# Residual graph propagation: adjacency matmul over ReLU layer-normalised features, blended with h

A Trainium2 kernel in raw Bass, and a series of changes to it. Each change is traced through the code, then its result is given.

The kernel adds to x 0.9 times adj @ relu(layernorm(x)) and 0.1 times `L0_gnn_h`, working on 256 pieces of adj of 2048 columns each. The sync engine loads pieces into six `raw` slots. The scalar engine writes a high part `a_hi`, the vector engine writes the remainder `a_lo`, both in three slots, and the tensor engine accumulates three products per segment in eight PSUM banks, after a first block done directly in fp32. Pieces 0 to 127 serve eight output chunks at once, and pieces 128 to 255 serve one chunk after another. Layer statistics, scaling and the high and low parts of h are made unit by unit, the first before the main loops and the rest at pieces fixed by schedule tables, and finished chunks are combined with `residual` and stored. Order between engines comes from counting semaphores such as `hi_ready`, `lo_ready`, `piece_used`, `h_full_ready` and `finished_ready`.

## The reference

~~~python
import numpy as np
import jax
import jax.numpy as jnp
def _softmax(x, axis=-1):
    return jax.nn.softmax(x, axis=axis)
def _gelu(x):
    return jax.nn.gelu(x, approximate=True)
def _silu(x):
    return jax.nn.silu(x)
def _sigmoid(x):
    return jax.nn.sigmoid(x)
def _layernorm(x, axis=-1, eps=1e-05):
    m = jnp.mean(x, axis=axis, keepdims=True)
    v = jnp.var(x, axis=axis, keepdims=True)
    return (x - m) / jnp.sqrt(v + eps)
def _scatter_add(tgt, idx, src, axis=0):
    return tgt.at[idx].add(src)
def _segment_sum(src, seg, n):
    return jax.ops.segment_sum(src, seg, n)
kernel_name = 'mk_adj_preln_d1_adj_r2_30725a'
def setup_inputs(seed: int=0):
    np.random.seed(seed)
    _w = jnp.asarray
    def _rec_inputs():
        import jax
        import jax.numpy as jnp
        _gk = jax.random.key(seed)
        x = -0.0005207 + 1.001 * jax.random.normal(jax.random.fold_in(_gk, 1), (8192, 128), jnp.float32)
        _a = jax.random.bernoulli(jax.random.fold_in(_gk, 2), 0.00195312, (8192, 8192))
        _a = jnp.logical_or(_a, jnp.swapaxes(_a, -1, -2))
        _a = jnp.logical_or(_a, jnp.eye(8192, dtype=bool))
        _af = _a.astype(jnp.float32)
        _af = _af * jax.random.uniform(jax.random.fold_in(_gk, 3), (8192, 8192), jnp.float32, 0.05, 1)
        adj = _af
        return (x, adj)
    x, adj = _rec_inputs()
    def _L0_gnn_setup():
        import jax, jax.numpy as jnp
        import numpy as np
        ALPHA = 0.1
        N, F = (8192, 128)
        key = jax.random.key(seed)
        k1, k2, k3 = jax.random.split(key, 3)
        x = jax.random.normal(k1, (N, F), dtype=jnp.float32)
        adj = jax.random.uniform(k2, (N, N), dtype=jnp.float32)
        h = jax.random.normal(k3, (N, F), dtype=jnp.float32)
        return {'x': x, 'adj': adj, 'h': h}
    _L0_gnn_all = _L0_gnn_setup()
    _L0_gnn_in = {k: v for k, v in _L0_gnn_all.items() if k in ('h',)}
    del _L0_gnn_all
    return {'x': x, 'adj': adj, 'L0_gnn_h': _L0_gnn_in['h']}
def reference(x, adj, L0_gnn_h):
    import jax
    import jax.numpy as jnp
    def _L0_gnn_ref(x, adj, h):
        import jax, jax.numpy as jnp
        import numpy as np
        ALPHA = 0.1
        N, F = (8192, 128)
        return (1.0 - ALPHA) * (adj @ x) + ALPHA * h
    h = jnp.maximum(_layernorm(x, axis=-1), 0.0)
    x = x + _L0_gnn_ref(h, adj, L0_gnn_h)
    return x
_drawn_inputs = setup_inputs
def setup_inputs(seed=0):
    import zlib
    import numpy as np
    out = dict(_drawn_inputs(seed))
    spreads = {}
    factors = {'L0_gnn_h': 3.787}
    for name, (base, spread) in spreads.items():
        noise = np.random.default_rng([zlib.crc32(name.encode()), seed]).standard_normal(out[name].shape)
        drawn = base * np.exp(spread * noise) if base else spread * noise
        out[name] = jnp.asarray(drawn.astype(out[name].dtype))
    for name, factor in factors.items():
        out[name] = (out[name] * factor).astype(out[name].dtype)
    return out
~~~

## The kernel

This version passes the check below.

~~~python
from contextlib import ExitStack
import concourse.bass as bass
from concourse import mybir
N, F = 8192, 128
P = 128
BLOCKS = N // P
SEG = 512
CHUNKS = N // SEG
QUAD = 4
PIECE = QUAD * SEG
ALPHA = 0.1
EPS = 1e-5
WIDE = 8
QUADS = WIDE // QUAD
WIDE_PIECES = BLOCKS * QUADS
TALL_PIECES = BLOCKS // QUAD
PIECES = WIDE_PIECES + (CHUNKS - WIDE) * TALL_PIECES
NATIVE = QUADS
RAW_SLOTS, SPLIT_SLOTS = 6, 3
EARLY, EARLY_LOW = 24, 6
PARTS = {_q: 2 for _q in range(EARLY)}
LOW_PARTS = {_q: 2 for _q in range(EARLY_LOW)}
PART = PIECE // 2
UNIT = 4
UNITS = BLOCKS // UNIT
X_RING, H_RING = 6, 4
GROUPS = [(0, 1), (1, UNIT)] + [(_b, _b + UNIT) for _b in range(UNIT, BLOCKS, UNIT)]
LOAD_X_AT = {4: 1}
STATS_AT, AGGREGATE_AT, SHIFT_AT = {3: list(range(UNIT, 2 * UNIT))}, {3: 2}, {4: 2}
SCALE_AT, HIGH_H_AT, LOW_H_AT = {5: (1, 0), 6: (1, 1)}, {6: 1}, {7: 1}
for _u in range(2, UNITS):
    _d = UNIT * QUADS * _u - 11
    LOAD_X_AT[_d] = _u
    for _k in range(UNIT):
        STATS_AT[_d + _k] = [_u * UNIT + _k]
    AGGREGATE_AT[_d + 4] = SHIFT_AT[_d + 5] = _u + 1
    SCALE_AT[_d + 7], SCALE_AT[_d + 8] = (_u, 0), (_u, 1)
    HIGH_H_AT[_d + 9] = LOW_H_AT[_d + 10] = _u
FINISH = [(0, WIDE_PIECES), (1, WIDE_PIECES + 3)]
for _j in range(1, CHUNKS - WIDE):
    FINISH.append((WIDE + _j - 1, WIDE_PIECES + TALL_PIECES * _j + 1))
    if _j + 1 < WIDE:
        FINISH.append((_j + 1, WIDE_PIECES + TALL_PIECES * _j + 8))
FINISH.append((CHUNKS - 1, PIECES))
FINISH_AT = {at: n for n, (_, at) in enumerate(FINISH)}
TURN_OF = {c: n for n, (c, _) in enumerate(FINISH)}
RES_RING = 8
RES_LOAD_AT, RES_SUM_AT = {}, {}
for _n, (_, _at) in enumerate(FINISH):
    RES_LOAD_AT[44 + 10 * _n if _n < RES_RING else _at - 9] = _n
    RES_SUM_AT[45 + 10 * _n if _n < RES_RING else _at - 8] = _n
WARM_UP = 15
def parts(q):
    n = PARTS.get(q, 1)
    width = PIECE // n
    return [(i, slice(i * width, (i + 1) * width)) for i in range(n)]
def split_through(q, i=None):
    own = PARTS.get(q, 1) if i is None else i + 1
    return sum(PARTS.get(k, 1) for k in range(NATIVE, q)) + own
def low_parts(q):
    n = LOW_PARTS.get(q, 1)
    width = PIECE // n
    return [(i, slice(i * width, (i + 1) * width)) for i in range(n)]
def low_through(q, i=None):
    own = LOW_PARTS.get(q, 1) if i is None else i + 1
    return sum(LOW_PARTS.get(k, 1) for k in range(NATIVE, q)) + own
def part_of(q, seg):
    return seg * PARTS.get(q, 1) // QUAD
def low_part_of(q, seg):
    return seg * LOW_PARTS.get(q, 1) // QUAD
def pieces_of_chunk(c):
    if c < WIDE:
        return WIDE_PIECES - QUADS + c // QUAD + 1
    return WIDE_PIECES + (c - WIDE + 1) * TALL_PIECES
def build(nc, x, adj_early, adj_wide, adj_tall, res, out):
    fp32, fp32r, bf16 = mybir.dt.float32, mybir.dt.float32r, mybir.dt.bfloat16
    ALU = mybir.AluOpType
    ACT = mybir.ActivationFunctionType
    ctx = ExitStack()
    with ctx:
        def sb(name, shape, dt=fp32):
            return ctx.enter_context(nc.sbuf_tensor(name, shape, dt))
        def sem(name):
            return ctx.enter_context(nc.semaphore(name))
        h_hi = sb("h_hi", [P, BLOCKS, F], fp32r)
        h_lo = sb("h_lo", [P, BLOCKS, F], fp32r)
        raw = sb("raw", [P, RAW_SLOTS, PIECE])
        a_hi = sb("a_hi", [P, SPLIT_SLOTS, PIECE], fp32r)
        a_lo = sb("a_lo", [P, SPLIT_SLOTS, PIECE], fp32r)
        x_sb = sb("x_sb", [P, X_RING * UNIT, F])
        h_full = sb("h_full", [P, H_RING * UNIT, F])
        res_sb = sb("res_sb", [P, 2, SEG])
        residual = sb("residual", [P, RES_RING, SEG])
        finished = sb("finished", [P, 2, SEG])
        stats = sb("stats", [P, BLOCKS, 6])
        mean_var = sb("mean_var", [P, BLOCKS, 2])
        var_eps = sb("var_eps", [P, BLOCKS])
        exponent = sb("exponent", [P, UNIT])
        rstd = sb("rstd", [P, BLOCKS])
        shift = sb("shift", [P, BLOCKS])
        warm = sb("warm", [P, SEG // 2], bf16)
        acc = ctx.enter_context(nc.psum_tensor("acc", [P, WIDE, SEG], fp32))
        x_landed = [sem(f"x_landed{n}") for n in range(UNITS + 1)]
        part_landed = [[sem(f"part_landed{s}_{i}") for i in range(2)] for s in range(RAW_SLOTS)]
        raw_landed = [sem(f"raw_landed{s}") for s in range(RAW_SLOTS)]
        res_landed = sem("res_landed")
        stored = [sem(f"stored{s}") for s in range(2)]
        warm_ready = sem("warm_ready")
        exponent_ready = sem("exponent_ready")
        stats_ready = sem("stats_ready")
        mean_var_ready = sem("mean_var_ready")
        var_eps_ready = sem("var_eps_ready")
        rstd_ready = sem("rstd_ready")
        positive_ready = sem("positive_ready")
        scale_ready = sem("scale_ready")
        first_h_ready = sem("first_h_ready")
        h_full_ready = sem("h_full_ready")
        h_hi_ready = sem("h_hi_ready")
        h_lo_ready = sem("h_lo_ready")
        hi_ready = sem("hi_ready")
        lo_ready = sem("lo_ready")
        piece_used = sem("piece_used")
        residual_ready = sem("residual_ready")
        finished_ready = sem("finished_ready")
        def landed_turn(q):
            return sum(1 for k in range(q % RAW_SLOTS, q + 1, RAW_SLOTS) if (k in PARTS) == (q in PARTS))
        def wait_landed(engine, q, i):
            if q in PARTS:
                engine.wait_ge(part_landed[q % RAW_SLOTS][i], 16 * landed_turn(q))
            else:
                engine.wait_ge(raw_landed[q % RAW_SLOTS], 16 * landed_turn(q))
        def in_x(k):
            return k % (X_RING * UNIT)
        def in_h(k):
            return k % (H_RING * UNIT)
        block = ctx.enter_context(nc.Block())
        @block.sync
        def _(sp):
            def load_x(n, a, b):
                if a >= X_RING * UNIT:
                    sp.wait_ge(h_full_ready, a // UNIT - X_RING + 1)
                sp.dma_start(x_sb[:, in_x(a):in_x(a) + b - a, :], x[:, a:b, :]).then_inc(x_landed[n], 16)
            def load_piece(q):
                if q >= RAW_SLOTS + NATIVE:
                    sp.wait_ge(lo_ready, low_through(q - RAW_SLOTS))
                elif q >= RAW_SLOTS:
                    sp.wait_ge(piece_used, q - RAW_SLOTS + 1)
                for i, cols in parts(q):
                    if q in PARTS:
                        source = adj_early[q, i, :, :]
                    elif q < WIDE_PIECES:
                        source = adj_wide[q - EARLY, :, :]
                    else:
                        source = adj_tall[q - WIDE_PIECES, :, :]
                    landed = part_landed[q % RAW_SLOTS][i] if q in PARTS else raw_landed[q % RAW_SLOTS]
                    sp.dma_start(raw[:, q % RAW_SLOTS, cols], source).then_inc(landed, 16)
            def load_residual(n):
                if n:
                    sp.wait_ge(residual_ready, n)
                sp.dma_start(res_sb[:, :, :], res[FINISH[n][0], :, :, :]).then_inc(res_landed, 16)
            def store(n):
                sp.wait_ge(finished_ready, n + 1)
                sp.dma_start(out[FINISH[n][0], :, :], finished[:, n % 2, :]).then_inc(stored[n % 2], 16)
            load_x(0, 0, 1)
            load_piece(0)
            load_x(1, 1, UNIT)
            for q in range(1, PIECES):
                if q in LOAD_X_AT:
                    u = LOAD_X_AT[q]
                    load_x(u + 1, u * UNIT, (u + 1) * UNIT)
                load_piece(q)
                if q in RES_LOAD_AT:
                    load_residual(RES_LOAD_AT[q])
                if q - RAW_SLOTS - 1 in FINISH_AT:
                    store(FINISH_AT[q - RAW_SLOTS - 1])
            last = len(FINISH) - 1
            sp.wait_ge(finished_ready, last + 1)
            sp.dma_start(out[FINISH[last][0], :, 0:SEG // 2],
                         finished[:, last % 2, 0:SEG // 2]).then_inc(stored[last % 2], 16)
            sp.wait_ge(finished_ready, last + 2)
            sp.dma_start(out[FINISH[last][0], :, SEG // 2:SEG],
                         finished[:, last % 2, SEG // 2:SEG]).then_inc(stored[last % 2], 16)
            sp.wait_ge(stored[(last + 1) % 2], 16 * ((last + 1) // 2))
            sp.wait_ge(stored[last % 2], 16 * (last // 2 + 2))
        @block.gpsimd
        def _(pool):
            nc.gpsimd.memset(warm[:, :], 0.0).then_inc(warm_ready, 1)
            nc.gpsimd.memset(exponent[:, :], -0.5).then_inc(exponent_ready, 1)
            pool.wait_ge(exponent_ready, 1)
            for g, (a, b) in enumerate(GROUPS):
                pool.wait_ge(var_eps_ready, g + 1)
                nc.gpsimd.tensor_tensor(rstd[:, a:b], var_eps[:, a:b], exponent[:, 0:b - a],
                                        ALU.pow).then_inc(rstd_ready, 1)
        @block.scalar
        def _(act):
            def scale_h(blocks):
                for k in blocks:
                    last = nc.scalar.activation(h_full[:, in_h(k), :], x_sb[:, in_x(k), :], ACT.Relu,
                                                bias=shift[:, k:k + 1], scale=rstd[:, k:k + 1])
                return last
            def high_h(u):
                act.wait_ge(h_full_ready, u + 1)
                a, at = u * UNIT, in_h(u * UNIT)
                nc.scalar.activation(h_hi[:, a:a + UNIT, :], h_full[:, at:at + UNIT, :],
                                     ACT.Copy).then_inc(h_hi_ready, 1)
            def scale_unit(u, half):
                a = u * UNIT + 2 * half
                if half == 0:
                    g = next(g for g, (first, end) in enumerate(GROUPS) if first <= a < end)
                    act.wait_ge(scale_ready, g)
                    if u >= H_RING:
                        act.wait_ge(h_lo_ready, u - H_RING + 1)
                last = scale_h(range(a, a + 2))
                if half == 1:
                    last.then_inc(h_full_ready, 1)
            act.wait_ge(scale_ready, 1)
            scale_h(range(1, UNIT)).then_inc(h_full_ready, 1)
            act.wait_ge(first_h_ready, 1)
            high_h(0)
            for q in range(NATIVE, PIECES):
                for i, cols in parts(q):
                    wait_landed(act, q, i)
                    if i == 0 and q >= NATIVE + SPLIT_SLOTS:
                        act.wait_ge(piece_used, q - SPLIT_SLOTS + 1)
                    nc.scalar.activation(a_hi[:, q % SPLIT_SLOTS, cols], raw[:, q % RAW_SLOTS, cols],
                                         ACT.Copy).then_inc(hi_ready, 1)
                if q in SCALE_AT:
                    scale_unit(*SCALE_AT[q])
                if q in HIGH_H_AT:
                    high_h(HIGH_H_AT[q])
        @block.vector
        def _(dve):
            def statistics(k):
                return nc.vector.bn_stats(stats[:, k, :], x_sb[:, in_x(k), :])
            def wait_x(k):
                if k % UNIT == 0 and k:
                    dve.wait_ge(x_landed[k // UNIT + 1], 16)
            def aggregate(g):
                a, b = GROUPS[g]
                dve.wait_ge(stats_ready, g + 1)
                for k in range(a, b):
                    last = nc.vector.bn_aggr(mean_var[:, k, :], stats[:, k, :])
                last.then_inc(mean_var_ready, 1)
                dve.wait_ge(mean_var_ready, g + 1)
                nc.vector.tensor_scalar(var_eps[:, a:b], mean_var[:, a:b, 1], EPS, None,
                                        ALU.add).then_inc(var_eps_ready, 1)
            def make_shift(g):
                a, b = GROUPS[g]
                dve.wait_ge(rstd_ready, g + 1)
                nc.vector.scalar_tensor_tensor(out=shift[:, a:b], in0=mean_var[:, a:b, 0], scalar=-1.0,
                                               in1=rstd[:, a:b], op0=ALU.mult,
                                               op1=ALU.mult).then_inc(scale_ready, 1)
            def low_h(u):
                a, at = u * UNIT, in_h(u * UNIT)
                dve.wait_ge(h_hi_ready, u + 1)
                nc.vector.tensor_tensor(h_lo[:, a:a + UNIT, :], h_full[:, at:at + UNIT, :],
                                        h_hi[:, a:a + UNIT, :].bitcast(fp32), ALU.subtract).then_inc(h_lo_ready, 1)
            def low_a(q):
                for i, cols in low_parts(q):
                    dve.wait_ge(hi_ready, split_through(q, i if q in LOW_PARTS else None))
                    if i == 0 and q >= NATIVE + SPLIT_SLOTS:
                        dve.wait_ge(piece_used, q - SPLIT_SLOTS + 1)
                    nc.vector.tensor_tensor(a_lo[:, q % SPLIT_SLOTS, cols], raw[:, q % RAW_SLOTS, cols],
                                            a_hi[:, q % SPLIT_SLOTS, cols].bitcast(fp32),
                                            ALU.subtract).then_inc(lo_ready, 1)
            def add_residual(n):
                dve.wait_ge(res_landed, 16 * (n + 1))
                if n >= RES_RING:
                    dve.wait_ge(finished_ready, n - RES_RING + 1)
                nc.vector.scalar_tensor_tensor(out=residual[:, n % RES_RING, :], in0=res_sb[:, 1, :], scalar=ALPHA,
                                               in1=res_sb[:, 0, :], op0=ALU.mult,
                                               op1=ALU.add).then_inc(residual_ready, 1)
            def finish(n, cols):
                c = FINISH[n][0]
                if cols.start == 0:
                    dve.wait_ge(residual_ready, n + 1)
                    dve.wait_ge(piece_used, pieces_of_chunk(c))
                    if n >= 2:
                        dve.wait_ge(stored[n % 2], 16 * (n // 2))
                nc.vector.scalar_tensor_tensor(out=finished[:, n % 2, cols], in0=acc[:, c % WIDE, cols],
                                               scalar=1.0 - ALPHA, in1=residual[:, n % RES_RING, cols],
                                               op0=ALU.mult, op1=ALU.add).then_inc(finished_ready, 1)
            dve.wait_ge(x_landed[0], 16)
            statistics(0).then_inc(stats_ready, 1)
            aggregate(0)
            nc.vector.tensor_scalar(x_sb[:, 0, :], x_sb[:, 0, :], mean_var[:, 0, 0:1], 0.0, ALU.subtract,
                                    ALU.max).then_inc(positive_ready, 1)
            dve.wait_ge(positive_ready, 1)
            dve.wait_ge(rstd_ready, 1)
            nc.vector.tensor_scalar(h_full[:, 0, :], x_sb[:, 0, :], rstd[:, 0:1], None,
                                    ALU.mult).then_inc(first_h_ready, 1)
            dve.wait_ge(x_landed[1], 16)
            for k in range(1, UNIT):
                last = statistics(k)
            last.then_inc(stats_ready, 1)
            aggregate(1)
            make_shift(1)
            low_h(0)
            for q in range(NATIVE, PIECES):
                low_a(q)
                for k in STATS_AT.get(q, []):
                    wait_x(k)
                    last = statistics(k)
                    if any(k == end - 1 for _, end in GROUPS):
                        last.then_inc(stats_ready, 1)
                if q in AGGREGATE_AT:
                    aggregate(AGGREGATE_AT[q])
                if q in SHIFT_AT:
                    make_shift(SHIFT_AT[q])
                if q in LOW_H_AT:
                    low_h(LOW_H_AT[q])
                if q in FINISH_AT:
                    finish(FINISH_AT[q], slice(0, SEG))
                if q in RES_SUM_AT:
                    add_residual(RES_SUM_AT[q])
            last = len(FINISH) - 1
            finish(last, slice(0, SEG // 2))
            finish(last, slice(SEG // 2, SEG))
        @block.tensor
        def _(pe):
            pe.wait_ge(warm_ready, 1)
            for _ in range(WARM_UP):
                nc.tensor.matmul(acc[:, WIDE - 1, 0:SEG // 2], warm[:, 0:P], warm[:, :], start=True, stop=True)
            pe.wait_ge(first_h_ready, 1)
            for q in range(NATIVE):
                for j in range(QUAD):
                    wait_landed(pe, q, part_of(q, j))
                    last = nc.tensor.matmul(acc[:, q * QUAD + j, :], h_full[:, 0, :],
                                            raw[:, q, j * SEG:(j + 1) * SEG], start=True, stop=False)
                last.then_inc(piece_used, 1)
            for q in range(NATIVE, WIDE_PIECES):
                k, quad, slot = q // QUADS, q % QUADS, q % SPLIT_SLOTS
                fresh = quad == 0 and (k == 1 or k % UNIT == 0)
                if fresh:
                    pe.wait_ge(h_hi_ready, k // UNIT + 1)
                for j in range(QUAD):
                    cols = slice(j * SEG, (j + 1) * SEG)
                    pe.wait_ge(hi_ready, split_through(q, part_of(q, j)))
                    nc.tensor.matmul(acc[:, quad * QUAD + j, :], h_hi[:, k, :], a_hi[:, slot, cols],
                                     start=False, stop=False)
                if fresh:
                    pe.wait_ge(h_lo_ready, k // UNIT + 1)
                for j in range(QUAD):
                    cols = slice(j * SEG, (j + 1) * SEG)
                    nc.tensor.matmul(acc[:, quad * QUAD + j, :], h_lo[:, k, :], a_hi[:, slot, cols],
                                     start=False, stop=False)
                for j in range(QUAD):
                    cols = slice(j * SEG, (j + 1) * SEG)
                    pe.wait_ge(lo_ready, low_through(q, low_part_of(q, j)))
                    last = nc.tensor.matmul(acc[:, quad * QUAD + j, :], h_hi[:, k, :], a_lo[:, slot, cols],
                                            start=False, stop=(k == BLOCKS - 1))
                last.then_inc(piece_used, 1)
            for q in range(WIDE_PIECES, PIECES):
                c, p = WIDE + (q - WIDE_PIECES) // TALL_PIECES, (q - WIDE_PIECES) % TALL_PIECES
                slot, bank = q % SPLIT_SLOTS, acc[:, c % WIDE, :]
                if p == 0:
                    pe.wait_ge(finished_ready, TURN_OF[c % WIDE] + 1)
                pe.wait_ge(hi_ready, split_through(q))
                for b in range(QUAD):
                    k, cols = p * QUAD + b, slice(b * SEG, (b + 1) * SEG)
                    nc.tensor.matmul(bank, h_hi[:, k, :], a_hi[:, slot, cols], start=(k == 0), stop=False)
                    nc.tensor.matmul(bank, h_lo[:, k, :], a_hi[:, slot, cols], start=False, stop=False)
                pe.wait_ge(lo_ready, low_through(q))
                for b in range(QUAD):
                    k, cols = p * QUAD + b, slice(b * SEG, (b + 1) * SEG)
                    last = nc.tensor.matmul(bank, h_hi[:, k, :], a_lo[:, slot, cols], start=False,
                                            stop=(k == BLOCKS - 1))
                last.then_inc(piece_used, 1)
def kernel(x, adj, L0_gnn_h):
    import numpy as np
    import concourse.bacc as bacc
    from concourse.bass_utils import run_bass_kernel_spmd
    x, adj, h0 = np.asarray(x), np.asarray(adj), np.asarray(L0_gnn_h)
    wide = WIDE * SEG
    adj_wide = np.ascontiguousarray(
        adj[:wide].reshape(QUADS, QUAD, SEG, BLOCKS, P).transpose(3, 0, 4, 1, 2)
    ).reshape(WIDE_PIECES, P, PIECE)
    adj_early = np.ascontiguousarray(adj_wide[:EARLY].reshape(EARLY, P, 2, PART).transpose(0, 2, 1, 3))
    adj_tall = np.ascontiguousarray(
        adj[wide:].reshape(CHUNKS - WIDE, SEG, TALL_PIECES, QUAD, P).transpose(0, 2, 4, 3, 1)
    ).reshape(PIECES - WIDE_PIECES, P, PIECE)
    x_t = x.reshape(CHUNKS, SEG, F).transpose(0, 2, 1)
    h0_t = h0.reshape(CHUNKS, SEG, F).transpose(0, 2, 1)
    arrays = {
        "x_dram": np.ascontiguousarray(x.reshape(BLOCKS, P, F).transpose(1, 0, 2)),
        "early_dram": adj_early,
        "wide_dram": np.ascontiguousarray(adj_wide[EARLY:]),
        "tall_dram": adj_tall,
        "res_dram": np.ascontiguousarray(np.stack([x_t, h0_t], axis=2)),
    }
    nc = bacc.Bacc("TRN2", target_bir_lowering=False, num_devices=1)
    ins = [nc.dram_tensor(name, a.shape, mybir.dt.from_np(a.dtype), kind="ExternalInput").ap()
           for name, a in arrays.items()]
    out = nc.dram_tensor("out_dram", (CHUNKS, F, SEG), mybir.dt.float32, kind="ExternalOutput").ap()
    build(nc, *ins, out)
    result = run_bass_kernel_spmd(nc, [arrays], core_ids=[0]).results[0]["out_dram"]
    return np.ascontiguousarray(result.reshape(CHUNKS, F, SEG).transpose(0, 2, 1)).reshape(N, F)
~~~

## The check

Each version is built for the chip and then run in the instruction-level simulator with its race detector on. The run must end, and the outputs must be finite and agree with the reference within bounds. A version can fail by a data race (a PSUM bank conflict among them), a semaphore race, a deadlock, NaN or inf, wrong values, a read of memory that it has not written, or a refusal by the build. The simulator fills memory that was never written with NaN and refuses most reads of bytes that still belong to an earlier tile.

## Change 1, to the kernel above

~~~diff
--- before.py
+++ after.py
@@ -295,9 +295,18 @@
             last.then_inc(stats_ready, 1)
             aggregate(1)
             make_shift(1)
+            dve.wait_ge(x_landed[2], 16)
+            for k in range(UNIT, 2 * UNIT):
+                last = statistics(k)
+            last.then_inc(stats_ready, 1)
+            aggregate(2)
             low_h(0)
             for q in range(NATIVE, PIECES):
                 low_a(q)
+                if q == NATIVE:
+                    make_shift(2)
+                if q == 6:
+                    low_h(1)
                 for k in STATS_AT.get(q, []):
                     wait_x(k)
                     last = statistics(k)
~~~

The change adds, before the vector engine's main loop, statistics and `aggregate(2)` for the second unit, plus `make_shift(2)` at `q == NATIVE` and `low_h(1)` at `q == 6`, leaving the existing schedule tables as they are. Two things are to be checked: whether each wait on `stats_ready`, `mean_var_ready` and `scale_ready` still covers the group it names, and whether `h_lo_ready` counts each unit once.

Before the loop, `statistics` runs for block 0, for blocks 1 to 3 and now for blocks 4 to 7, so `stats_ready` reaches 3, and the added `aggregate(2)` waits for exactly 3. `STATS_AT` still lists blocks 4 to 7 at piece 3, and `AGGREGATE_AT` still gives 2 there.

At piece 3 the vector engine therefore writes blocks 4 to 7 of `stats` again, on the way to a count of 4, and then meets `dve.wait_ge(stats_ready, g + 1)` with g = 2. The threshold 3 was met before the loop, so `bn_aggr` reads block 4 of `stats` with nothing ordering it after the second write. The Trainium skill's VectorE page says the drain between ops does not make a same-engine read after write safe. This is a data race, though the rewritten numbers are equal, so this read alone would not harm a chip.

`mean_var_ready` and `scale_ready` count group 2 twice as well. `low_h(1)` runs at piece 6 and again through `LOW_H_AT` at piece 7, so `h_lo_ready` reaches 3 with two units done. That second fault comes after piece 3.

Verdict: it fails with a data race.

Result: the version failed with a data race.

~~~text
RaceCondition: Single-core race (core 0)
READ(stats) without proper synchronization with prior op WRITE(stats) which is DVE instruction #29, but this READ is only synchronized with DVE instructions through #22.
Prior Instruction I-1693 : DVE BNStats wait:S[x_landed2]>=16 out=[dt.float32@stats_set+24:[[384, 128], [1, 6]]] in=[dt.float32@x_sb_set+512:[[3072, 128], [1, 128]]] 
Current Instruction I-1698 : DVE BNStatsAggregate wait:S[stats_ready]>=3 out=[dt.float32@mean_var_set+8:[[128, 128], [1, 2]]] in=[dt.float32@stats_set+24:[[384, 128], [1, 6]]] 
~~~

## Change 2, to the kernel above

This one passes the check and is taken as given; a later change starts from it.

~~~diff
--- before.py
+++ after.py
@@ -99,6 +99,7 @@
         rstd = sb("rstd", [P, BLOCKS])
         shift = sb("shift", [P, BLOCKS])
         warm = sb("warm", [P, SEG // 2], bf16)
+        heads = sb("heads", [P, 6, 8])
         acc = ctx.enter_context(nc.psum_tensor("acc", [P, WIDE, SEG], fp32))
         x_landed = [sem(f"x_landed{n}") for n in range(UNITS + 1)]
         part_landed = [[sem(f"part_landed{s}_{i}") for i in range(2)] for s in range(RAW_SLOTS)]
@@ -106,6 +107,7 @@
         res_landed = sem("res_landed")
         stored = [sem(f"stored{s}") for s in range(2)]
         warm_ready = sem("warm_ready")
+        heads_landed = sem("heads_landed")
         exponent_ready = sem("exponent_ready")
         stats_ready = sem("stats_ready")
         mean_var_ready = sem("mean_var_ready")
@@ -213,6 +215,10 @@
                 last = scale_h(range(a, a + 2))
                 if half == 1:
                     last.then_inc(h_full_ready, 1)
+            for q in range(3):
+                act.dma_start(heads[:, 2 * q:2 * q + 2, :], adj_early[q, :, :, 0:8].rearrange("i p n -> p i n")
+                              ).then_inc(heads_landed, 16)
+            act.wait_ge(heads_landed, 48)
             act.wait_ge(scale_ready, 1)
             scale_h(range(1, UNIT)).then_inc(h_full_ready, 1)
             act.wait_ge(first_h_ready, 1)
~~~

## Change 3, on top of change 2

~~~diff
--- before.py
+++ after.py
@@ -218,7 +218,6 @@
             for q in range(3):
                 act.dma_start(heads[:, 2 * q:2 * q + 2, :], adj_early[q, :, :, 0:8].rearrange("i p n -> p i n")
                               ).then_inc(heads_landed, 16)
-            act.wait_ge(heads_landed, 48)
             act.wait_ge(scale_ready, 1)
             scale_h(range(1, UNIT)).then_inc(h_full_ready, 1)
             act.wait_ge(first_h_ready, 1)
~~~

The change removes the scalar engine's wait on `heads_landed`, so the three DMAs into `heads` are still issued but no instruction waits for them. Two things are to be checked: whether no instruction reads or overwrites `heads` while those DMAs are in flight, and whether the scalar engine's later reads of `x_sb`, `shift` and `rstd` are ordered by `scale_ready` alone.

`heads` is the destination of three `act.dma_start` calls, each filling its own rows `2 * q:2 * q + 2`, and it is an operand of nothing else, so its bytes are in no data race. `scale_ready` reaches 1 in `make_shift(1)`, which waits for `rstd_ready` at 2. That follows `var_eps_ready`, `mean_var_ready` and `stats_ready` at 2, and those statistics follow `dve.wait_ge(x_landed[1], 16)`. The first activations' reads of `x_sb`, `shift` and `rstd` are ordered.

What remains is the end of the program. Each DMA carries `.then_inc(heads_landed, 16)`, 48 in all, and the removed line was the one wait on that semaphore. Issuing a DMA is not completing it: by the Trainium skill's DMA page the full count of 16 is reached only after the data has landed. The sync engine's closing waits name `stored`, which counts other DMAs.

The program can therefore end with all three increments ordered before no engine, which is a semaphore race. `out` does not depend on `heads`, so a chip's values would not be harmed; it is the check's rule that is broken.

Verdict: it fails with a semaphore race.

Result: the version failed with a semaphore race.

~~~text
SemaphoreRace: The program ends on core 0 but no engine of the core is ordered after these semaphore increments. Wait for each on core 0 before the program ends (a plain Pool drain also waits for Pool's own DMAs):
  semaphore $139 heads_landed: Activation (I-717) (incremented it to 16), Activation (I-718) (incremented it to 32), Activation (I-719) (incremented it to 48)
~~~

## Change 4, to the kernel above

~~~diff
--- before.py
+++ after.py
@@ -15,9 +15,10 @@
 WIDE_PIECES = BLOCKS * QUADS
 TALL_PIECES = BLOCKS // QUAD
 PIECES = WIDE_PIECES + (CHUNKS - WIDE) * TALL_PIECES
-NATIVE = QUADS
+NATIVE_BLOCKS = 1
+NATIVE = NATIVE_BLOCKS * QUADS
 RAW_SLOTS, SPLIT_SLOTS = 6, 3
-EARLY, EARLY_LOW = 24, 6
+EARLY, EARLY_LOW = 24, 20
 PARTS = {_q: 2 for _q in range(EARLY)}
 LOW_PARTS = {_q: 2 for _q in range(EARLY_LOW)}
 PART = PIECE // 2
~~~

The change writes `NATIVE` as a product with the same value and raises `EARLY_LOW` from 6 to 20, so more pieces have their `a_lo` computed in two halves. Two things are to be checked: whether every threshold from `low_through` matches the `lo_ready` increments made by `low_a`, and whether `split_through(q, i)` covers the `a_hi` columns that each half reads.

`NATIVE` stays 1 × 2 = 2. `LOW_PARTS` now holds 2 for pieces 0 to 19, and both `low_a`, through `low_parts`, and `low_through` read that one table. Pieces 2 to 19 make 36 increments of `lo_ready` and each later piece makes one, so `low_through(19)` is 36 and `low_through(20)` is 37. The sync engine's `low_through(q - RAW_SLOTS)` includes both halves before a `raw` slot is refilled. In the tensor engine, `low_part_of` gives half 0 for segments 0 and 1 and half 1 for segments 2 and 3, which are columns 0 to 1023 and 1024 to 2047, as `low_a` writes them.

`PARTS` holds 2 for pieces 0 to 23, so for pieces up to 19 the scalar engine splits `a_hi` at the same column 1024. Half i of `low_a` waits for `split_through(q, i)`, the count reached when the scalar engine has written those same columns, and that write followed the landing of the `raw` half. Pieces 20 to 23 are outside `LOW_PARTS`, so their single subtraction waits for `split_through(q)`, both halves.

Verdict: it passes the check.

Result: the version passed the check.

## Change 5, to the kernel above

~~~diff
--- before.py
+++ after.py
@@ -47,13 +47,15 @@
 RES_RING = 8
 RES_LOAD_AT, RES_SUM_AT = {}, {}
 for _n, (_, _at) in enumerate(FINISH):
-    RES_LOAD_AT[44 + 10 * _n if _n < RES_RING else _at - 9] = _n
-    RES_SUM_AT[45 + 10 * _n if _n < RES_RING else _at - 8] = _n
-WARM_UP = 15
+    RES_LOAD_AT[12 + 12 * _n if _n < RES_RING else _at - 5] = _n
+    RES_SUM_AT[20 + 12 * _n if _n < RES_RING else _at - 2] = _n
+WARM_UP = 12
 def parts(q):
     n = PARTS.get(q, 1)
     width = PIECE // n
     return [(i, slice(i * width, (i + 1) * width)) for i in range(n)]
+def part_number(q, i):
+    return sum(PARTS.get(k, 1) for k in range(q)) + i
 def split_through(q, i=None):
     own = PARTS.get(q, 1) if i is None else i + 1
     return sum(PARTS.get(k, 1) for k in range(NATIVE, q)) + own
~~~

The change moves the pieces at which residuals are loaded and summed, lowers `WARM_UP` from 15 to 12, and adds an uncalled helper, `part_number`. Two things are to be checked: whether the sync and vector engines' waits on `residual_ready` and `res_landed` can always be met at the new positions, and whether each `add_residual(n)` precedes `finish(n)` and follows the last read of its `residual` slot.

For n from 0 to 7 the load stands at piece 12 + 12n and the sum at 20 + 12n. From n = 8 the loads stand at 188, 195, 204, 211, 220, 227, 236 and 251, and the sums at 191, 198, 207, 214, 223, 230, 239 and 254. Load n waits for `residual_ready` at n, made by sum n − 1, which lies at least four pieces earlier; every piece and store that sum needs has already been issued. Sum n waits for `res_landed` at 16(n + 1), and its load lies at least three pieces earlier. The sync engine reaches piece q after `low_a(q - 6)`, which is before that sum, so no circle closes. One load is in flight at a time, so `res_sb` is never overwritten early.

Sums 0 to 7 end at piece 104, before the first `finish` at 128, and later sums stand two pieces before theirs. Sum n from 8 on reuses the slot of n − 8 and waits for `finished_ready` at n − 7, which `finish(n - 8)` supplies.

With `WARM_UP` at 12, bank 7 is still rewritten with `start=True`.

Verdict: it passes the check.

Result: the version passed the check.

## Change 6, to the kernel above

~~~diff
--- before.py
+++ after.py
@@ -213,6 +213,7 @@
                 last = scale_h(range(a, a + 2))
                 if half == 1:
                     last.then_inc(h_full_ready, 1)
+                    high_h(u)
             act.wait_ge(scale_ready, 1)
             scale_h(range(1, UNIT)).then_inc(h_full_ready, 1)
             act.wait_ge(first_h_ready, 1)
@@ -224,10 +225,12 @@
                         act.wait_ge(piece_used, q - SPLIT_SLOTS + 1)
                     nc.scalar.activation(a_hi[:, q % SPLIT_SLOTS, cols], raw[:, q % RAW_SLOTS, cols],
                                          ACT.Copy).then_inc(hi_ready, 1)
+                if q == 4:
+                    scale_unit(1, 0)
+                if q == 5:
+                    scale_unit(1, 1)
                 if q in SCALE_AT:
                     scale_unit(*SCALE_AT[q])
-                if q in HIGH_H_AT:
-                    high_h(HIGH_H_AT[q])
         @block.vector
         def _(dve):
             def statistics(k):
@@ -256,8 +259,8 @@
                 nc.vector.tensor_tensor(h_lo[:, a:a + UNIT, :], h_full[:, at:at + UNIT, :],
                                         h_hi[:, a:a + UNIT, :].bitcast(fp32), ALU.subtract).then_inc(h_lo_ready, 1)
             def low_a(q):
-                for i, cols in low_parts(q):
-                    dve.wait_ge(hi_ready, split_through(q, i if q in LOW_PARTS else None))
+                for i, cols in parts(q):
+                    dve.wait_ge(hi_ready, split_through(q, i))
                     if i == 0 and q >= NATIVE + SPLIT_SLOTS:
                         dve.wait_ge(piece_used, q - SPLIT_SLOTS + 1)
                     nc.vector.tensor_tensor(a_lo[:, q % SPLIT_SLOTS, cols], raw[:, q % RAW_SLOTS, cols],
~~~

The change calls `high_h` from `scale_unit`, adds `scale_unit` calls for unit 1 at pieces 4 and 5 beside `SCALE_AT`, and makes `low_a` iterate over `parts(q)`. Two things are to be checked: whether `h_full_ready` and `h_hi_ready` advance once per unit, and whether the `low_through` thresholds equal the `lo_ready` increments that `low_a` makes.

Unit 1 now has two sets of calls: the new lines at pieces 4 and 5, and `SCALE_AT`, which still gives (1, 0) at piece 5 and (1, 1) at piece 6. At piece 5 the scalar engine runs `scale_unit(1, 1)`, raising `h_full_ready` to 2, and its new last line runs `high_h(1)`, which waits for 2 and reads blocks 4 to 7 of `h_full`. `SCALE_AT` then runs `scale_unit(1, 0)`. Its wait is `scale_ready` at 2, already met, and u = 1 is below `H_RING`, so the `h_lo_ready` wait is skipped. The activation writes block 4 of `h_full` ordered after the writes counted by `h_full_ready`, but not after the read in `high_h(1)`. That is a data race. It rewrites equal values, so that overlap alone would not harm a chip, but both counters now advance twice for unit 1.

`low_a` over `parts(q)` makes 44 increments for pieces 2 to 23, where `low_through(23)` is 26. That second fault starts at piece 6, whose split the scalar engine issues after the rewrite at piece 5.

Verdict: it fails with a data race.

Result: the version failed with a data race.

~~~text
RaceCondition: Single-core race (core 0)
WRITE(h_full) without proper synchronization with prior op READ(h_full) which is Activation instruction #17, but this WRITE is only synchronized with Activation instructions through #16.
Prior Instruction I-747 : ACT Activation wait:S[h_full_ready]>=2 out=[dt.float32r@h_hi_set+512:[[8192, 128], [1, 512]]] in=[dt.float32@h_full_set+512:[[2048, 128], [1, 512]], 0, 1, 0] func=ActivationFunctionType.Copy  update:S[h_hi_ready]++1
Current Instruction I-749 : ACT Activation wait:S[scale_ready]>=2 out=[dt.float32@h_full_set+512:[[2048, 128], [1, 128]]] in=[dt.float32@x_sb_set+512:[[3072, 128], [1, 128]], dt.float32@shift_set+4:[[64, 128], [1, 1]], dt.float32@rstd_set+4:[[64, 128], [1, 1]], 0] func=ActivationFunctionType.Relu 
~~~

## Change 7, to the kernel above

~~~diff
--- before.py
+++ after.py
@@ -320,7 +320,7 @@
         def _(pe):
             pe.wait_ge(warm_ready, 1)
             for _ in range(WARM_UP):
-                nc.tensor.matmul(acc[:, WIDE - 1, 0:SEG // 2], warm[:, 0:P], warm[:, :], start=True, stop=True)
+                nc.tensor.matmul(acc[:, WIDE - 1, :], warm[:, 0:P], warm[:, :], start=True, stop=True)
             pe.wait_ge(first_h_ready, 1)
             for q in range(NATIVE):
                 for j in range(QUAD):
@@ -346,7 +346,7 @@
                                      start=False, stop=False)
                 for j in range(QUAD):
                     cols = slice(j * SEG, (j + 1) * SEG)
-                    pe.wait_ge(lo_ready, low_through(q, low_part_of(q, j)))
+                    pe.wait_ge(lo_ready, split_through(q, part_of(q, j)))
                     last = nc.tensor.matmul(acc[:, quad * QUAD + j, :], h_hi[:, k, :], a_lo[:, slot, cols],
                                             start=False, stop=(k == BLOCKS - 1))
                 last.then_inc(piece_used, 1)
~~~

The change widens the warm-up matmul's output to the whole of `acc[:, WIDE - 1, :]` and makes the wide phase's wait on `lo_ready` use `split_through` and `part_of`. Two things are to be checked: whether the warm-up output's shape agrees with the moving operand `warm[:, :]`, and whether the `split_through` thresholds agree with the `lo_ready` increments that `low_a` makes.

`warm` is declared `[P, SEG // 2]`, so the moving operand `warm[:, :]` has 256 columns and the stationary operand `warm[:, 0:P]` has 128. A matmul computes lhsT.T @ rhs, so its result is 128 × 256. The output is now `acc[:, WIDE - 1, :]`, and `acc` is declared `[P, WIDE, SEG]`, so that slice names 512 columns of bank 7. The output asks for twice the columns that the moving operand supplies, and the build refuses the instruction where the warm-up loop first creates it.

The second place holds a fault of its own. `low_a` makes one increment of `lo_ready` per piece from piece 6 on, so the count is 13 after piece 10. For piece 8, segment 2, `split_through(8, 1)` is 14, which needs `low_a(11)`. That waits for `piece_used` at 9, which the tensor engine gives only after piece 8, so the two would wait for each other. The refusal is met first, because it stops the build before anything runs.

Verdict: the build refuses it.

Result: the version was refused by the build.

~~~text
AssertionError: matmul output free dimension mismatch: expected 256 (rhs free dimension), but got 512
  line 395, in kernel: build(nc, *ins, out)
  line 319, in build: @block.tensor
  line 323, in _: nc.tensor.matmul(acc[:, WIDE - 1, :], warm[:, 0:P], warm[:, :], start=True, stop=True)
~~~
